# A change to a kernel

A Trainium2 kernel in raw Bass. Each change is traced through the code before it is run; then its result is given, and at the end why.

## The inputs

The reference program's inputs, by name, type and shape:

~~~text
x: float32 [8, 256, 512]
cond_2048: float32 [8, 512]
L0_cond_Wq: float32 [256, 256]
L0_cond_Wk: float32 [256, 256]
L0_cond_Wv: float32 [256, 256]
L0_cond_b: float32 [1]
L0_ffn_gate_W_packed: int32 [4096, 256]
L0_ffn_gate_scales: float32 [4096, 16]
L0_ffn_up_W_packed: int32 [4096, 256]
L0_ffn_up_scales: float32 [4096, 16]
L0_ffn_down_W_packed: int32 [512, 2048]
L0_ffn_down_scales: float32 [512, 128]
~~~

## The kernel

This version passes the check below. Parts that the changes do not touch are left out, as marked.

~~~python
from contextlib import ExitStack
import concourse.bass as bass
import numpy as np
from concourse import mybir
P = 128
B, C, T = 8, 256, 512
F = 4096
NHEAD, DH = 16, 16
CK = C // P
TT = T // P
BLOCK = 32
QUADS = NHEAD // 4
UNIT_HEADS = P // DH
HALF = 64
SLOTS = NHEAD // 2
SEED_ROW = 48
MAX_ROW = 51
STACK_ROWS = 53
SEED_Q = 1024.0
MASK_K = 32768.0
MAX_K = 16.0
SCORE_SCALE = DH ** -0.5
Y_SCALE = 64.0
W_SCALE = 64.0
I_SCALE = 64.0
CODE_SCALE = 2.0 ** 6
UNITS = F // P
GROUP = 4
CHUNKS = B * C // 512
STEPS = CHUNKS * UNITS
RING = 2 * GROUP
IN_RING = GROUP + 1
AHEAD_UNITS = 3
LAST_CHUNK = (CHUNKS - 1) * UNITS
LAST_SHARED = LAST_CHUNK // GROUP - 1
SOLO = 2
PAIRS = UNITS // 2
PAIR_RING = 3
BLOCKS = 7
A11, A12, A22, S3, S4, S1, S2 = range(BLOCKS)
B11, B21, B22, T1, T2, T3, T4 = range(BLOCKS)
PRODUCTS = ((A11, B11), (A12, B21), (S2, T2), (S1, T1), (S3, T3), (S4, B22), (A22, T4))
C11, C12, C21, C22 = range(4)
SUMS_AT, SUMS_TURN, SUMS_END = 30 * 8, 31, 94
HALVED = 4
WORDS = 2 * P + 2 * P + 256
DQ_STEPS = 3
STACK_DMAS = 10
MAX_DMAS = 2
def build(nc, x, mask, bias, wq, wk, wv, packed, scales, out):
    f32, f16, f8, u32 = mybir.dt.float32, mybir.dt.float16, mybir.dt.float8e4, mybir.dt.uint32
    ALU, ACT, AX = mybir.AluOpType, mybir.ActivationFunctionType, mybir.AxisListType
    ctx = ExitStack()
    with ctx:
        def sb(name, shape, dt):
            return ctx.enter_context(nc.sbuf_tensor(name, shape, dt))
        def ps(name, shape, dt):
            return ctx.enter_context(nc.psum_tensor(name, shape, dt))
        def sem(name):
            return ctx.enter_context(nc.semaphore(name))
# ... lines 61 to 72 left out
        f_dram = nc.dram_tensor("w_whole", [UNITS, P, 2, 512], f32, kind="Internal").ap()
        s_dram = nc.dram_tensor("w_sums", [PAIRS, P, 4, 2, 512], f16, kind="Internal").ap()
        w_dram = nc.dram_tensor("w_parts", [UNITS, P, 2, 2, WORDS], f16, kind="Internal").ap()
        big = sb("big", [P, 8192], f32)
        p_exp = big[:, :].rearrange("p (k e i q) -> p k e i q", k=TT, e=2, i=2)
        p_new = big[:, 0:2048].rearrange("p (n e q) -> p n e q", n=2, e=2)
        p_half = big[:, 2048:8192].bitcast(f16).rearrange("p (s c e i q) -> p s c e i q", s=3, c=2, e=2, i=2)
        pair_c = big[:, 0:4096].rearrange("p (r m n t) -> p r m n t", r=2, m=2, n=4)
        u2 = big[:, 4096:4608].rearrange("p (m t) -> p m t", m=2)
        pair_in = [big[:, 4608 + i * 1536:6144 + i * 1536].bitcast(f16).rearrange("p (r w) -> p r w", r=PAIR_RING)
                   for i in range(2)]
        acc = sb("acc", [P, 4, T], f32)
        stack = NHEAD * T
        wide = sb("wide", [P, 3 * stack], f16)
        q_stack = wide[:, 0:stack].rearrange("p (b s q) -> p b s q", b=2, q=T)
        k_stack = wide[:, stack:2 * stack].rearrange("p (b s q) -> p b s q", b=2, q=T)
        fast_w = [store[:, 0:BLOCKS * 1024].rearrange("p (n a w) -> p n a w", n=BLOCKS, a=2) for store in (
            dq[:, 0:BLOCKS * 512].bitcast(f16), wide[:, 0:BLOCKS * 1024], wide[:, BLOCKS * 1024:2 * BLOCKS * 1024])]
        v_words = TT * NHEAD * 32
        v_rows = wide[:, 2 * stack:2 * stack + 2 * v_words].bitcast(f32).rearrange(
            "p (u n d) -> p u n d", u=2, n=TT * UNIT_HEADS)
        v_half = wide[:, 2 * stack:2 * stack + 2 * v_words].rearrange(
            "p (u n c d) -> p u n c d", u=2, n=TT * UNIT_HEADS, c=2)
        parts = wide[:, 2 * stack + 2 * v_words:].rearrange("p (u n q) -> p u n q", u=2, q=T)
        qk = [[[parts[:, u, 2 * s + i, :] for i in range(2)] for u in range(2)] for s in range(2)]
# ... lines 98 to 101 left out
        gelu = sb("gelu", [P, 2, T], f32)
        inter = sb("inter", [P, T], f32)
# ... lines 104 to 129 left out
        any_dram = nc.dram_tensor("any_keys", [B, 1], f32, kind="Internal").ap()
        seed_dram = nc.dram_tensor("seed_rows", [B, 3, T], f16, kind="Internal").ap()
        qk_dram = nc.dram_tensor("qk_parts", [2, 4, DH, UNIT_HEADS, T], f16, kind="Internal").ap()
        psum = ps("psum", [P, 8, 512], f32)
        p_av, p_misc = psum[:, 6, :], psum[:, 7, :]
        def part_bank(n):
            return psum[:, n % 4, :]
        def score_bank(b, i):
            return 2 * i if b < SOLO else 0
        def out_bank(j, r):
            return psum[:, 2 + r % 2 if j < LAST_SHARED else 4 + r, :]
# ... lines 141 to 195 left out
        s_f_s = sem("s_f_s")
        s_hi_s = sem("s_hi_s")
        s_lo_s = sem("s_lo_s")
        s_out = sem("s_out")
        t_step = sem("t_step")
        fast_in = [sem(f"fast_in{i}") for i in range(PAIR_RING)]
        part_mm = sem("part_mm")
        part_kept = sem("part_kept")
        part_sum = sem("part_sum")
        pair_gelu = sem("pair_gelu")
        pair_inter = sem("pair_inter")
        pair_hi = sem("pair_hi")
        pair_lo = sem("pair_lo")
        gate_mm = sem("gate_mm")
        up_mm = sem("up_mm")
        gelu_s = sem("gelu_s")
        inter_s = sem("inter_s")
        in_hi_s = sem("in_hi_s")
        in_lo_s = sem("in_lo_s")
        sum_mm = sem("sum_mm")
# ... lines 216 to 220 left out
        AHEAD = 10
        PLAN = (
# ... lines 223 to 231 left out
        SHARED_PLAN = (
# ... lines 233 to 241 left out
        WORK = ("Q0", "K0", "Q1", "K1", "V0", "V1")
# ... lines 243 to 262 left out
        def of_batch(b, g):
            return (b, g) if g < 4 else (b + 1, g - 4)
        def of_side(side, g):
            return side if g < 4 else 1 - side
        def head_of(g, e, i):
            return 8 * (g // 2) + 4 * e + 2 * (g % 2) + i
        def v_at(g, e, i, k):
            h = head_of(g, e, i)
            return h // UNIT_HEADS, UNIT_HEADS * k + h % UNIT_HEADS
        def attention():
            for b in range(B):
                yield b, 0, "any", None
                for g in range(QUADS):
                    for step, arg in plan(g, b == 0, b == B - 1, b >= SOLO):
                        yield b, g, step, arg
            for step in "| A2 | A3 | AO | | Y | YN | |".split():
                yield B, 0, step, None
        def ffn(c):
            for u in range(UNITS * c, UNITS * (c + 1)):
                for step in ("G0", "G1", "G2", "G3", "U0", "U1", "U2", "U3"):
                    yield u, step, None
                if u >= GROUP and u % GROUP == 0:
                    for r in range(4):
                        for i in range(GROUP):
                            yield u, "D", (u // GROUP - 1, r, i)
        def last_chunk():
            late = []
            for r in range(PAIRS):
# ... lines 291 to 293 left out
                            yield r - 1, late.pop(0), None
                        yield r, "product", (n, m)
                    if (r, n) == (0, 1):
                        for row in range(4):
                            for i in range(GROUP):
                                yield r, "D", (LAST_SHARED, row, i)
                late = ["gelu", "inter", "halves"]
                if r % 2 == 0 and r > 0:
                    for row in range(4):
                        for i in range(GROUP):
                            if i == 1 and late:
                                yield r, late.pop(0), None
                            yield r, "D", (LAST_SHARED + r // 2, row, i)
            for step in late:
                yield PAIRS - 1, step, None
            for i in range(GROUP):
                for row in range(4):
                    yield PAIRS, "D", (STEPS // GROUP - 1, row, i)
        def schedule():
            steps = list(attention())
            ready = []
# ... lines 315 to 338 left out
        def wait_from(eng, sem, value):
            if not isinstance(value, int) or value > 0:
                eng.wait_ge(sem, value)
        def wait_apart(eng, spare, sem, value):
            eng.wait_ge(sem, value)
            eng.reg_mov(spare, 0)
        def half_slot(b, g, k):
            return (4 * (4 * (b - HALVED) + g) + k) % 3
        def v_slice(u):
            return v_half[:, u]
        def group_free(eng, n):
            wait_from(eng, sum_mm, 4 * (n // GROUP - 1))
        def pair(value):
            return float(np.array([value, value], np.float16).view(np.float32)[0])
        def load_x(sp, b):
            sp.dma_start(x_in, x[b].rearrange("(k p) t -> p k t", p=P)).then_inc(x_loaded, 16)
        def load_unit(sp, n):
            wait_from(sp, w_f_s, n - 1)
            sp.dma_start(dq_nibbles[:, n % 2, 1], packed[n]).then_inc(dq_in[n % 2], 16)
            sp.dma_start(dq_scales[:, n % 2],
                         scales[n].unsqueeze(1).broadcast_to([8, 16, WORDS])).then_inc(dq_in[n % 2], 16)
        def spill_unit(sp, n):
            sp.wait_ge(w_lo_s, n + 1)
            sp.dma_start(w_dram[n], w_ring[:, n % RING]).then_inc(w_out[n % RING], 16)
        def reload_unit(sp, n):
            group_free(sp, n)
            if n < UNITS + RING:
                sp.wait_ge(w_out[n % RING], 16 * (UNITS // RING))
            if n < LAST_CHUNK:
                sp.dma_start(w_ring[:, n % RING], w_dram[n % UNITS]).then_inc(w_in[n % RING], 16)
            else:
                sp.dma_start(w_ring[:, n % RING, :, :, 512:WORDS], w_dram[n % UNITS, :, :, :, 512:WORDS]).then_inc(
                    w_in[n % RING], 16)
        def spill_whole(sp, n):
            sp.wait_ge(w_f_s, n + 1)
            sp.dma_start(f_dram[n], dq_w[:, :, 0:512]).then_inc(f_out, 16)
        def load_pair(sp, p):
            if p == 0:
                sp.wait_ge(w_lo_s, UNITS)
            else:
                sp.wait_ge(s_lo_s, 2 * p)
            sp.wait_ge(f_out, 16 * UNITS)
            for i in range(2):
                for h in range(2):
                    sp.dma_start(pair_w[:, i, h].rearrange("p (e w) -> p e w", e=2),
                                 f_dram[2 * p + i, :, :, 256 * h:256 * h + 256]).then_inc(pair_w_in, 16)
        def spill_sums(sp, p, i):
            sp.wait_ge(s_lo_s, 2 * p + i + 1)
            sp.dma_start(s_dram[p, :, 2 * i:2 * i + 2], s_half[:, i]).then_inc(s_out, 16)
        def load_fast(sp, r):
            if r == 0:
                sp.wait_ge(s_f_s, 4 * PAIRS)
            elif r < PAIR_RING:
                sp.wait_ge(score_mm, 8 * 4 * B)
            else:
                sp.wait_ge(part_mm, len(PRODUCTS) * (r - PAIR_RING + 1))
            sp.wait_ge(s_out, 32 * PAIRS)
            slot = fast_w[r % PAIR_RING]
            for block, n, h in ((A11, 2 * r, 0), (A12, 2 * r, 1), (A22, 2 * r + 1, 1)):
                sp.dma_start(slot[:, block].rearrange("p a (e w) -> p (a e) w", e=2),
                             w_dram[n, :, :, :, 256 * h:256 * h + 256].rearrange("p a e w -> p (a e) w")).then_inc(
                                 fast_in[r % PAIR_RING], 16)
            sp.dma_start(slot[:, S3:BLOCKS], s_dram[r]).then_inc(fast_in[r % PAIR_RING], 16)
        def weight_sums(pool, p, n):
            even, odd = pair_w[:, 0], pair_w[:, 1]
            if n == 0:
                wait_apart(pool, pool_spare, pair_w_in, 64 * p + 64)
            else:
                wait_apart(pool, pool_spare, s_f_s, 4 * p + n)
            dst, a, b, op = ((even[:, 0], even[:, 0], odd[:, 0], ALU.subtract),
                             (s_sums[:, 1], odd[:, 1], even[:, 0], ALU.subtract),
                             (even[:, 1], even[:, 1], s_sums[:, 1], ALU.subtract),
                             (s_sums[:, 0], odd[:, 0], odd[:, 1], ALU.add))[n]
            nc.gpsimd.tensor_tensor(dst, a, b, op).then_inc(s_f_s, 1)
        def sums_of(i):
            return s_sums if i else pair_w[:, 0]
        def sums_hi(act, p, i):
            act.wait_ge(s_f_s, 4 * p + 4)
            wait_from(act, s_out, 32 * p)
            nc.scalar.activation(s_half[:, i, :, 0], sums_of(i), ACT.Copy, scale=CODE_SCALE * W_SCALE).then_inc(s_hi_s, 1)
        def sums_lo(dve, p, i):
            dve.wait_ge(s_hi_s, 2 * p + i + 1)
            nc.vector.scalar_tensor_tensor(out=s_half[:, i, :, 1], in0=sums_of(i), scalar=CODE_SCALE * W_SCALE,
                                           in1=s_half[:, i, :, 0], op0=ALU.mult, op1=ALU.subtract).then_inc(s_lo_s, 1)
        def quad_of(y, g):
            return y[:, :, g // 2 * P:g // 2 * P + P].rearrange(
                "p t (e l c) -> p t e l c", e=2, l=2)[:, :, :, g % 2, :]
        def sums_turn(u, step):
            at = 8 * u + 4 * (step[0] == "U") + int(step[1:]) - SUMS_AT if step != "D" else -1
            return divmod(at, SUMS_TURN) if 0 <= at < SUMS_TURN * (PAIRS + 1) and u < SUMS_END else (None, None)
        def store_rows(sp, c):
            for r in range(4):
                sp.wait_ge(acc_add, 4 * ((c + 1) * UNITS // GROUP - 1) + r + 1)
                sp.dma_start(out[(4 * c + r) * P:(4 * c + r + 1) * P, :], acc[:, r, :]).then_inc(stored, 16)
        def load_rows(sp, c):
            wait_from(sp, stored, 64 * c)
            sp.dma_start(acc[:, :, :], x.rearrange("b (k p) t -> p (b k) t", p=P)[:, 4 * c:4 * c + 4, :]).then_inc(acc_in, 16)
        def store_qk(sp, b, u, side):
            sp.wait_ge(qk_lo, 4 * b + 2 * u + side + 1)
            for n in (2 * side, 2 * side + 1):
                sp.dma_start(qk_dram[u, n].rearrange("r h q -> h r q"), parts[:, u, n]).then_inc(qk_out[u], 16)
# ... lines 440 to 450 left out
        def fill_stack(sp, b, side, u, again):
            sp.wait_ge(qk_out[u], 64 * b + 64)
            if again:
                sp.wait_ge(score_mm, 32 * (b - 2) + 16 * u + 16)
            for e in range(2):
                fill_half(sp, b, side, u, e)
        def move_max(sp, b, side, g):
            sp.wait_ge(max_lo_s, 4 * b + g + 1)
            for i in range(2):
                sp.dma_start(q_stack[MAX_ROW + i::HALF, side, 2 * g:2 * g + 2, :].rearrange(
                    "e h (t q) -> e (h t) q", q=P), max_rows[i][:, :]).then_inc(max_in, 16)
        def weight_f(pool, n):
            pool.wait_ge(dq_step, DQ_STEPS * n + DQ_STEPS)
            wait_from(pool, w_lo_s, n)
            wait_from(pool, f_out, 16 * n)
            nc.gpsimd.tensor_tensor(dq_w, dq_code.bitcast(f8),
                                    dq_scales[:, n % 2].unsqueeze(1).broadcast_to([P, 2, WORDS]),
                                    ALU.mult).then_inc(w_f_s, 1)
        def weight_hi(act, n):
            if n >= RING:
                group_free(act, n)
                act.wait_ge(w_out[n % RING], 16 * (n // RING))
            act.wait_ge(w_f_s, n + 1)
            nc.scalar.activation(w_ring[:, n % RING, 0], dq_w, ACT.Copy,
                                 scale=CODE_SCALE * W_SCALE).then_inc(w_hi_s, 1)
        def weight_lo(dve, n):
            dve.wait_ge(w_hi_s, n + 1)
            nc.vector.scalar_tensor_tensor(out=w_ring[:, n % RING, 1], in0=dq_w, scalar=CODE_SCALE * W_SCALE,
                                           in1=w_ring[:, n % RING, 0], op0=ALU.mult,
                                           op1=ALU.subtract).then_inc(w_lo_s, 1)
# ... lines 481 to 496 left out
        def _(sp):
# ... lines 498 to 522 left out
            for kind, b, g, step, arg in schedule():
                if kind == "ffn":
# ... lines 525 to 533 left out
                    elif step == "U0" and c and u % UNITS == 1:
                        store_rows(sp, c - 1)
                    elif step == "G2" and c and u % UNITS == 2:
                        load_rows(sp, c)
                    elif step == "U3" and u + AHEAD_UNITS < UNITS:
                        spill_whole(sp, u + AHEAD_UNITS)
                    elif step == "G1" and u == SUMS_END:
                        load_fast(sp, 0)
                    p, at = sums_turn(u, step)
                    if at == 8 and p < PAIRS:
                        load_pair(sp, p)
                    elif at == 1 and p > 0:
                        spill_sums(sp, p - 1, 0)
# ... lines 547 to 578 left out
        def _(pool):
# ... lines 580 to 590 left out
            def split_y(b, g):
                q = 4 * b + g
                if b >= 4:
                    pool.wait_ge(up_mm, UNITS * (b // 2 - 1))
                wait_apart(pool, pool_spare, y_norm, q + 1)
                if b == B - 1:
                    split_sums(q, g)
                    return
                hi, lo = (quad_of(y[:, :, b % 4 * C:b % 4 * C + C], g) for y in (y_hi, y_lo))
                f = y_f[:, :, :].rearrange("p t (e c) -> p t e c", e=2)
                nc.gpsimd.tensor_copy(hi, f).then_inc(y_hi_s, 1)
                wait_apart(pool, pool_spare, y_hi_s, q + 1)
                nc.gpsimd.tensor_tensor(lo, f, hi, ALU.subtract).then_inc(y_lo_s, 1)
            def split_sums(q, g):
# ... lines 605 to 621 left out
                wait_apart(pool, pool_spare, t_step, done + 8)
            def sums_low(g):
                t_hi, t_lo = (quad_of(part, g) for part in t_parts)
                wait_apart(pool, pool_spare, y_hi_s, 4 * (B - 1) + g + 1)
                nc.gpsimd.tensor_tensor(t_lo, t_f.rearrange("p n k (e c) -> p (n k) e c", e=2), t_hi,
                                        ALU.subtract).then_inc(y_lo_s, 1)
            def x_low(b):
                pool.wait_ge(x_hi_s, b + 1)
                nc.gpsimd.tensor_tensor(x_parts[1], x_in, x_parts[0],
                                        ALU.subtract).then_inc(x_lo_s, 1)
            def p_high(b, g, k, i):
                kk = 4 * (4 * b + g) + k
                pool.wait_ge(av_done, kk - 2)
                wait_apart(pool, pool_spare, exp_done, 2 * kk + i + 1)
                nc.gpsimd.tensor_copy(p_half[:, half_slot(b, g, k), 0, :, i], p_new[:, i]).then_inc(p_hi_s, 1)
            def clear_v(u):
                wait_apart(pool, pool_spare, av_done, 16 * (HALVED - 1) + 8 * u + 8)
                nc.gpsimd.memset(v_slice(u)[:, :, 0, DH:32], 0.0).then_inc(v_cleared, 1)
                wait_apart(pool, pool_spare, v_cleared, u + 1)
                nc.gpsimd.memset(v_slice(u)[:, :, 0, DH:DH + 1], 1.0 / Y_SCALE).then_inc(v_summed, 1)
            x_low(0)
            def inter_low(u):
                wait_apart(pool, pool_spare, in_hi_s, u + 1)
                nc.gpsimd.tensor_tensor(in_lo[:, u % IN_RING, :], inter[:, :], in_hi[:, u % IN_RING, :],
                                        ALU.subtract).then_inc(in_lo_s, 1)
            for kind, b, g, step, arg in schedule():
                if kind == "ffn":
# ... lines 649 to 652 left out
                        weight_f(pool, u + AHEAD_UNITS)
                    p, at = sums_turn(u, step)
                    if p != PAIRS and at in (18, 20, 22, 24):
                        weight_sums(pool, p, (at - 18) // 2)
                elif kind == "fast":
                    if (b, step, arg) == (0, "product", (1, 0)):
                        inter_low(LAST_CHUNK - 1)
                    elif step == "halves":
                        wait_apart(pool, pool_spare, pair_hi, b + 1)
                        nc.gpsimd.tensor_tensor(pair_in[1][:, b % PAIR_RING], pair_c[:, b % 2, 1].rearrange("p n t -> p (n t)"),
                                                pair_in[0][:, b % PAIR_RING], ALU.subtract).then_inc(pair_lo, 1)
                elif step == "YN":
                    split_y(*((b, g - 1) if g else (b - 1, 3)))
                    if b == B:
                        sums_low(3)
                elif step == "A0" and b == B - 1 and g:
                    sums_low(g - 1)
                elif step == "XH":
                    x_low(b + 1)
                elif step[0] == "S" and b >= HALVED:
                    p_high(b, g, int(step[1]), int(step[2]))
# ... lines 674 to 678 left out
        def _(act):
            def qk_part(b, side, u, first, bank):
                n = 4 * b + 2 * u + side
                if not first:
                    act.wait_ge(qk_out[u], 64 * b)
                    if side == 0 and u == 0:
                        act.wait_ge(any_set, b + 1)
                act.wait_ge(qk_proj, n + 1)
                scale = (1.0 if first else 1.0 / W_SCALE) if side else any_now[:, :]
                nc.scalar.activation(qk[side][u][0], bank, ACT.Copy, scale=scale).then_inc(qk_hi, 1)
# ... lines 689 to 699 left out
            def x_high(b):
                act.wait_ge(x_loaded, 16 * b + 16)
                wait_from(act, v_proj, 2 * b)
                nc.scalar.copy(x_parts[0], x_in).then_inc(x_hi_s, 1)
            def max_part(b, g, first):
                q = 4 * b + g
                act.wait_ge(max_t, q + 1)
                if not (first and g == 0):
                    act.wait_ge(max_in, 16 * MAX_DMAS * q)
                nc.scalar.activation(max_rows[0][:, :], p_misc[0:16, 0:P], ACT.Copy,
                                     scale=-1.0 / MAX_K).then_inc(max_hi_s, 1)
# ... lines 711 to 730 left out
            max_part(0, 0, True)
            def sums_high(g):
                act.wait_ge(t_step, 8 * g + 8)
                nc.scalar.copy(quad_of(t_parts[0], g), t_f.rearrange("p n k (e c) -> p (n k) e c", e=2)).then_inc(y_hi_s, 1)
            def copy_av(q):
                act.wait_ge(av_done, 4 * q + 4)
                wait_from(act, y_t, q)
                nc.scalar.copy(av_sb[:, :], p_av).then_inc(av_out, 1)
            def gelu_part(u):
                act.wait_ge(gate_mm, u + 1)
                wait_from(act, inter_s, u - 1)
                nc.scalar.activation(gelu[:, u % 2, :], psum[:, 2, :], ACT.Gelu_apprx_tanh,
                                     scale=1.0 / (Y_SCALE * W_SCALE)).then_inc(gelu_s, 1)
            def inter_high(u):
                act.wait_ge(inter_s, u + 1)
                if u >= IN_RING:
                    act.wait_ge(sum_mm, 4 * ((u - IN_RING) // GROUP + 1))
                nc.scalar.copy(in_hi[:, u % IN_RING, :], inter[:, :]).then_inc(in_hi_s, 1)
            for kind, b, g, step, arg in schedule():
                if kind == "ffn":
# ... lines 751 to 758 left out
                    if p != PAIRS and at in (28, 30):
                        sums_hi(act, p, (at - 28) // 2)
                    continue
                if kind == "fast":
                    c = pair_c[:, b % 2]
                    if (b, step, arg) == (0, "product", (0, 0)):
                        inter_high(LAST_CHUNK - 1)
                    elif step == "product" and arg == (0, 1):
                        act.wait_ge(part_mm, len(PRODUCTS) * b + 1)
                        wait_from(act, pair_lo, b - 1)
                        nc.scalar.copy(c[:, :, C22], part_bank(len(PRODUCTS) * b).rearrange(
                            "p (m t) -> p m t", m=2)).then_inc(part_kept, 1)
                    elif step == "gelu":
                        act.wait_ge(part_sum, len(PRODUCTS) * b + len(PRODUCTS))
                        nc.scalar.activation(c[:, 0], c[:, 0], ACT.Gelu_apprx_tanh,
                                             scale=1.0 / (Y_SCALE * W_SCALE)).then_inc(pair_gelu, 1)
                    elif step == "halves":
                        act.wait_ge(pair_inter, b + 1)
                        if b >= PAIR_RING:
                            act.wait_ge(sum_mm, 4 * (LAST_SHARED + 1 + (b - PAIR_RING) // 2 + 1))
                        nc.scalar.copy(pair_in[0][:, b % PAIR_RING], c[:, 1].rearrange("p n t -> p (n t)")).then_inc(pair_hi, 1)
                    continue
                q, first = 4 * b + g, b == 0
                if step[0] == "S":
                    k, i = int(step[1]), int(step[2])
                    act.wait_ge(score_mm, 8 * q + 2 * k + i + 1)
                    wait_from(act, av_done, 4 * q - 3 + k)
# ... lines 786 to 792 left out
                    nc.scalar.activation(p_exp[:, k, :, i], psum[:, bank:bank + 2, :], ACT.Exp,
                                         scale=SCORE_SCALE).then_inc(exp_done, 1)
                elif step == "AO":
                    copy_av(q - 1)
                elif step == "A0" and b == B - 1 and g:
                    sums_high(g - 1)
                elif step == "YN" and b == B:
                    sums_high(3)
                elif step == "MH":
                    max_part(*of_batch(b, g + 1), False)
                elif step == "MV":
                    nb, ng = of_batch(b, g + 1)
                    move_max(act, nb, of_side(b % 2, g + 1), ng)
                elif step[0:2] in WORK and step[2] == "h":
# ... lines 807 to 816 left out
        def _(dve):
# ... lines 818 to 823 left out
            nc.vector.reduce_max(any_b, mask_b, AX.X).then_inc(dve_own, 1)
            nc.vector.tensor_scalar(mask_s, mask_b, 1.0, MASK_K, ALU.subtract, ALU.mult).then_inc(dve_own, 1)
            nc.vector.tensor_scalar(bias_s, bias_b, 1.0 / (SCORE_SCALE * SEED_Q), None, ALU.mult).then_inc(dve_own, 1)
            dve.wait_ge(dve_own, 3)
            nc.vector.tensor_scalar(seed[:, 0, :], mask_s, any_b, None, ALU.mult).then_inc(dve_own, 1)
            nc.vector.tensor_scalar(bias_s, bias_s, any_b, None, ALU.mult).then_inc(dve_own, 1)
            dve.wait_ge(dve_own, 5)
            nc.vector.tensor_copy(bias_hi, bias_s).then_inc(dve_own, 1)
            dve.wait_ge(dve_own, 6)
            nc.vector.tensor_tensor(bias_lo, bias_s, bias_hi, ALU.subtract).then_inc(dve_own, 1)
            nc.vector.tensor_scalar(mask_s, mask_b, 0.0, None, ALU.mult).then_inc(dve_own, 1)
            dve.wait_ge(dve_own, 8)
            nc.vector.tensor_scalar(seed[:, 1, :], mask_s, bias_hi, None, ALU.add).then_inc(setup, 1)
            nc.vector.tensor_scalar(seed[:, 2, :], mask_s, bias_lo, None, ALU.add).then_inc(setup, 1)
            def qk_part(b, side, u, bank, first):
                n = 4 * b + 2 * u + side
                dve.wait_ge(qk_hi, n + 1)
                scale = (1.0 if first else 1.0 / W_SCALE) if side else any_now[:, :]
                nc.vector.scalar_tensor_tensor(out=qk[side][u][1], in0=bank, scalar=scale, in1=qk[side][u][0],
                                               op0=ALU.mult, op1=ALU.subtract).then_inc(qk_lo, 1)
            def reduce_maximum(b, g, n):
                q = 4 * b + g
                if n == 0:
                    wait_from(dve, max_t, q - 1)
                dve.wait_ge(max_mm, 16 * q + n + 1)
                column = 8 * (n % 2) + n // 2
                nc.vector.reduce_max(maxima[:, g % 2, column:column + 1], psum[:, 4 + n % 2, :], AX.X).then_inc(max_red, 1)
            def reduce_pair(b, g, n, bank):
                q = 4 * b + g
                if n == 0:
                    wait_from(dve, max_t, q - 1)
                dve.wait_ge(max_mm, 16 * q + n + 2)
                nc.vector.reduce_max(maxima[:, g % 2, n // 2:n // 2 + 9:8], psum[:, bank:bank + 2, :],
                                     AX.X).then_inc(max_red, 2)
            def max_part(b, g):
                q = 4 * b + g
                dve.wait_ge(max_hi_s, q + 1)
                nc.vector.scalar_tensor_tensor(out=max_rows[1][:, :], in0=p_misc[0:16, 0:P], scalar=-1.0 / MAX_K,
                                               in1=max_rows[0][:, :], op0=ALU.mult,
                                               op1=ALU.subtract).then_inc(max_lo_s, 1)
            def normalise(q):
                dve.wait_ge(y_t, q + 1)
                nc.vector.reciprocal(y_rec[:, :, :], y_rows[:, :, :, DH]).then_inc(y_rec_s, 1)
                dve.wait_ge(y_rec_s, q + 1)
                wait_from(dve, y_lo_s, q)
                nc.vector.tensor_tensor(y_f[:, :, :].rearrange("p k (h d) -> p k h d", h=4), y_rows[:, :, :, 0:DH],
                                        y_rec[:, :, :].unsqueeze(3).broadcast_to([P, TT, 4, DH]),
                                        ALU.mult).then_inc(y_norm, 1)
# ... lines 872 to 886 left out
            def inter_part(u):
                dve.wait_ge(gelu_s, u + 1)
                dve.wait_ge(up_mm, u + 1)
                wait_from(dve, in_lo_s, u)
                nc.vector.scalar_tensor_tensor(out=inter[:, :], in0=psum[:, 3, :],
                                               scalar=I_SCALE / (Y_SCALE * W_SCALE),
                                               in1=gelu[:, u % 2, :], op0=ALU.mult, op1=ALU.mult).then_inc(inter_s, 1)
            def add_rows(j, r):
                dve.wait_ge(sum_mm, 4 * j + r + 1)
                if j % (UNITS // GROUP) == 0:
                    dve.wait_ge(acc_in, 16 * (j // (UNITS // GROUP)) + 16)
                else:
                    dve.wait_ge(acc_add, 4 * (j - 1) + r + 1)
                nc.vector.scalar_tensor_tensor(out=acc[:, r, :], in0=out_bank(j, r), scalar=1.0 / (I_SCALE * W_SCALE),
                                               in1=acc[:, r, :], op0=ALU.mult, op1=ALU.add).then_inc(acc_add, 1)
            def sum_part(r, n):
                c, at = pair_c[:, r % 2], len(PRODUCTS) * r
                bank = part_bank(at + n).rearrange("p (m t) -> p m t", m=2)
                dve.wait_ge(part_mm, at + n + 1)
                if n == 1:
                    dve.wait_ge(part_kept, r + 1)
                else:
                    dve.wait_ge(part_sum, at + {2: 1, 3: 2, 4: 3, 5: 5, 6: 6}[n])
                if n == 2:
                    nc.vector.tensor_tensor(u2, bank, c[:, :, C22], ALU.add).then_inc(part_sum, 1)
                    return
                if n == 4:
                    nc.vector.tensor_tensor(c[:, :, C21], bank, u2, ALU.add).then_inc(part_sum, 1)
                dst, src = {1: (C11, C22), 3: (C12, None), 4: (C22, C12), 5: (C12, C12), 6: (C21, C21)}[n]
                nc.vector.tensor_tensor(c[:, :, dst], bank, u2 if src is None else c[:, :, src], ALU.add).then_inc(part_sum, 1)
            def p_low(b, g, k, i):
                kk = 4 * (4 * b + g) + k
                dve.wait_ge(p_hi_s, 2 * (kk - 16 * HALVED) + i + 1)
                dve.wait_ge(av_done, kk - 2)
                slot = p_half[:, half_slot(b, g, k), :, :, i]
                nc.vector.tensor_tensor(slot[:, 1], p_new[:, i], slot[:, 0], ALU.subtract).then_inc(p_lo_s, 1)
            def v_low(b, u):
                dve.wait_ge(v_hi_s, 2 * (b - HALVED) + u + 1)
                nc.vector.scalar_tensor_tensor(out=v_slice(u)[:, :, 1, 0:DH],
                                               in0=p_misc.rearrange("p (n d) -> p n d", d=DH),
                                               scalar=1.0 / W_SCALE, in1=v_slice(u)[:, :, 0, 0:DH],
                                               op0=ALU.mult, op1=ALU.subtract).then_inc(v_ready, 1)
            late = None
            for kind, b, g, step, arg in schedule():
# ... lines 931 to 947 left out
                elif kind == "fast":
                    if step == "D" and arg[2] == GROUP - 1:
                        add_rows(arg[0], arg[1])
                    elif step == "product" and arg[0] and arg[1]:
                        sum_part(b, arg[0])
                    elif step == "inter":
                        c = pair_c[:, b % 2]
                        dve.wait_ge(pair_gelu, b + 1)
                        nc.vector.scalar_tensor_tensor(out=c[:, 1], in0=c[:, 1], scalar=I_SCALE / (Y_SCALE * W_SCALE),
                                                       in1=c[:, 0], op0=ALU.mult, op1=ALU.mult).then_inc(pair_inter, 1)
                elif step == "any":
                    if b < B - 1:
                        nc.vector.tensor_copy(any_now[:, :], any_key[:, b + 1:b + 2]).then_inc(any_set, 1)
                elif step == "m":
                    if b < SOLO:
                        reduce_maximum(*of_batch(b, arg[0]), arg[1])
# ... lines 964 to 978 left out
        def _(pe):
            def first_qk(side, u, bank):
                for k in range(CK):
                    last = nc.tensor.matmul(bank, w_proj[side][:, k, u * P:(u + 1) * P], x_in[:, k, :],
                                            start=(k == 0), stop=(k == CK - 1))
                last.then_inc(qk_proj, 1)
            def first_v():
                for t in range(TT):
                    for k in range(CK):
                        last = nc.tensor.matmul(p_misc[:, t * P:(t + 1) * P], x_in[:, k, t * P:(t + 1) * P],
                                                w_proj[2][:, k, 0:P], start=(k == 0), stop=(k == CK - 1))
                last.then_inc(v_proj, 1)
            def project_qk(side, u, k):
                for n, (i, j) in enumerate(((0, 0), (0, 1), (1, 0))):
                    last = nc.tensor.matmul(p_misc, w_parts[side][i][:, k, u * P:(u + 1) * P], x_parts[j][:, k, :],
                                            start=(k == 0 and n == 0), stop=(k == CK - 1 and n == 2))
                if k == CK - 1:
                    last.then_inc(qk_proj, 1)
# ... lines 997 to 1005 left out
            def max_tile(b, side, g, n, bank):
                if n == 0:
                    pe.wait_ge(stack_in[g // 2], 16 * STACK_DMAS * b + 16 * STACK_DMAS)
                e, i, t = n % 2, n // 8, n // 2 % 4
                rows, s = slice(HALF * e, HALF * e + MAX_ROW), 2 * g + i
                nc.tensor.matmul(psum[:, bank + e, :], q_stack[rows, side, s, t * P:(t + 1) * P],
                                 k_stack[rows, side, s, :], start=True, stop=True).then_inc(max_mm, 1)
            def early_tile(g, n):
                if (g, n) == (0, 2):
                    pe.wait_ge(qk_lo, 4)
                if n % 2 == 0:
                    wait_from(pe, max_red, 16 * g + n - 2)
                max_tile(0, 0, g, n, 4 - n // 2 % 2 * 2)
            def lone_tile(b, side, g, n):
                pe.wait_ge(max_red, 16 * (4 * b + g) + n - 1)
                max_tile(b, side, g, n, 4)
            def tile_pair(b, side, g, n):
                pe.wait_ge(max_red, 16 * (4 * b + g) + n)
                max_tile(b, side, g, n, 4)
                max_tile(b, side, g, n + 1, 4)
            def transpose_maxima(b, g):
                pe.wait_ge(max_red, 16 * (4 * b + g) + 16)
                nc.tensor.transpose(p_misc[0:16, 0:P], maxima[:, g % 2, :], ident[:, :]).then_inc(max_t, 1)
# ... lines 1029 to 1068 left out
            def transpose_y(q):
                pe.wait_ge(av_out, q + 1)
                for t in range(TT):
                    last = nc.tensor.transpose(p_av[:, t * P:(t + 1) * P], av_sb[:, t * P:(t + 1) * P], ident[:, :])
                last.then_inc(y_t, 1)
# ... lines 1074 to 1087 left out
            def three_products(dst, u, m, k):
                w, c = w_ring[:, u % RING], u // UNITS % 2
                cols = slice((k // 2 * 2 + m) * P, (k // 2 * 2 + m) * P + P)
                hi, lo = (y[:, k, 512 * c:512 * c + 512] for y in (y_hi, y_lo))
                nc.tensor.matmul(dst, w[:, 0, k % 2, cols], hi, start=(k == 0), stop=False)
                nc.tensor.matmul(dst, w[:, 0, k % 2, cols], lo, start=False, stop=False)
                return nc.tensor.matmul(dst, w[:, 1, k % 2, cols], hi, start=False, stop=(k == TT - 1))
            def wait_bank(u, used, freed):
                if u > GROUP and u % GROUP == 1:
                    pe.wait_ge(acc_add, 4 * (u // GROUP - 1) + used + 3)
                else:
                    wait_from(pe, freed, u)
# ... lines 1100 to 1111 left out
            def up(u, k):
                if k == 0:
                    wait_bank(u, 1, inter_s)
                last = three_products(psum[:, 3, :], u, 1, k)
                if k == TT - 1:
                    last.then_inc(up_mm, 1)
            def down(j, r, i):
                u = GROUP * j + i
                if r == 0 and j <= LAST_SHARED:
                    pe.wait_ge(in_lo_s, u + 1)
                elif r == 0:
                    for n in (u - u % 2, u - u % 2 + 1):
                        pe.wait_ge(w_in[n % RING], 16 * (n // RING - UNITS // RING) + 16)
                    pe.wait_ge(pair_lo, (u - LAST_CHUNK) // 2 + 1)
                if i == 0:
                    if j == LAST_SHARED and r == 2:
                        pe.wait_ge(y_norm, 4 * B)
                    if j > LAST_SHARED:
                        pe.wait_ge(acc_add, 4 * (j - 1) + r + 1)
                    elif j < LAST_SHARED:
                        if r < 2:
                            pe.wait_ge((gelu_s, inter_s)[r], GROUP * j + GROUP + 1)
                        else:
                            pe.wait_ge(acc_add, 4 * j + r - 1)
                slot = u % RING - u % 2
                w_hi, w_lo = (w_ring[:, slot:slot + 2, p, u % 2, 4 * P:4 * P + 256] for p in range(2))
                dst, rows = out_bank(j, r), slice(r * P, (r + 1) * P)
                if j <= LAST_SHARED:
                    v_hi, v_lo = (v[:, u % IN_RING, rows] for v in (in_hi, in_lo))
                else:
                    n = (u - LAST_CHUNK) // 2 % PAIR_RING
                    v_hi, v_lo = (v[:, n, T * (u % 2):T * (u % 2) + T][:, rows] for v in pair_in)
                nc.tensor.matmul(dst, v_hi, w_hi, start=(i == 0), stop=False)
                nc.tensor.matmul(dst, v_hi, w_lo, start=False, stop=False)
                last = nc.tensor.matmul(dst, v_lo, w_hi, start=False, stop=(i == GROUP - 1))
                if i == GROUP - 1:
                    last.then_inc(sum_mm, 1)
            def product(r, n, m):
                t = len(PRODUCTS) * r + n
                if m == 0:
                    if n == 0:
                        pe.wait_ge(fast_in[r % PAIR_RING], 64 * (r // PAIR_RING) + 64)
                    if t < 2:
                        pe.wait_ge(exp_done, 32 * B)
                    if t == 2:
                        pe.wait_ge(y_lo_s, 4 * B)
                    if t < 2:
                        pe.wait_ge(y_lo_s, 4 * (B - 1))
                    elif t < 4:
                        pe.wait_ge((gelu_s, inter_s)[t - 2], LAST_CHUNK)
                    elif (t - 4) % len(PRODUCTS) == 0:
                        pe.wait_ge(part_kept, (t - 4) // len(PRODUCTS) + 1)
                    else:
                        q, k = divmod(t - 4, len(PRODUCTS))
                        pe.wait_ge(part_sum, len(PRODUCTS) * q + {1: 1, 2: 2, 3: 3, 4: 5, 5: 6, 6: 7}[k])
                block, moving = PRODUCTS[n]
                dst = part_bank(t)[:, C * m:C * m + C]
# ... lines 1169 to 1231 left out
def by_parity(a, axis):
    shape = a.shape
    a = a.reshape(*shape[:axis], shape[axis] // 256, 128, 2, *shape[axis + 1:])
    return a.swapaxes(axis + 1, axis + 2).reshape(shape)
def kernel(**inputs):
# ... lines 1237 to 1240 left out
    def ffn_units(gate, up, down):
        r = gate.shape[0] // 2
        gu = np.stack([a.reshape(2, r, F // P, P).transpose(2, 1, 0, 3) for a in (gate, up)], axis=3).reshape(F // P, r, 4 * P)
        d = down.reshape(F // 256, r, 2, 256).transpose(0, 2, 1, 3).reshape(F // P, r, 256)
        return np.ascontiguousarray(np.concatenate([gu, d], axis=2))
# ... lines 1246 to 1260 left out
    args = {k: nc.dram_tensor(k, v.shape, mybir.dt.from_np(v.dtype), kind="ExternalInput").ap()
            for k, v in arrays.items()}
    out = nc.dram_tensor("out", (B * C, T), mybir.dt.float32, kind="ExternalOutput").ap()
# ... lines 1264 to 1268 left out
~~~

## The check

Each version is built for the chip and then run in the instruction-level simulator with its race detector on. The run must end, and the outputs must be finite and agree with the reference within bounds. A version can fail by a data race, a semaphore race, a deadlock, NaN or inf, wrong values, a read of memory that it has not written, or a refusal by the build. The simulator fills memory that was never written with NaN and refuses most reads of bytes that still belong to an earlier tile.

## Change 1, to the kernel above

~~~diff
--- before.py
+++ after.py
@@ -36,12 +36,13 @@
 SOLO = 2
 PAIRS = UNITS // 2
 PAIR_RING = 3
+INTER_RING = 4
 BLOCKS = 7
 A11, A12, A22, S3, S4, S1, S2 = range(BLOCKS)
 B11, B21, B22, T1, T2, T3, T4 = range(BLOCKS)
 PRODUCTS = ((A11, B11), (A12, B21), (S2, T2), (S1, T1), (S3, T3), (S4, B22), (A22, T4))
 C11, C12, C21, C22 = range(4)
-SUMS_AT, SUMS_TURN, SUMS_END = 30 * 8, 31, 94
+SUMS_AT, SUMS_TURN, SUMS_END = 31 * 8, 31, 94
 HALVED = 4
 WORDS = 2 * P + 2 * P + 256
 DQ_STEPS = 3
@@ -79,8 +80,6 @@
         p_half = big[:, 2048:8192].bitcast(f16).rearrange("p (s c e i q) -> p s c e i q", s=3, c=2, e=2, i=2)
         pair_c = big[:, 0:4096].rearrange("p (r m n t) -> p r m n t", r=2, m=2, n=4)
         u2 = big[:, 4096:4608].rearrange("p (m t) -> p m t", m=2)
-        pair_in = [big[:, 4608 + i * 1536:6144 + i * 1536].bitcast(f16).rearrange("p (r w) -> p r w", r=PAIR_RING)
-                   for i in range(2)]
         acc = sb("acc", [P, 4, T], f32)
         stack = NHEAD * T
         wide = sb("wide", [P, 3 * stack], f16)
@@ -88,6 +87,8 @@
         k_stack = wide[:, stack:2 * stack].rearrange("p (b s q) -> p b s q", b=2, q=T)
         fast_w = [store[:, 0:BLOCKS * 1024].rearrange("p (n a w) -> p n a w", n=BLOCKS, a=2) for store in (
             dq[:, 0:BLOCKS * 512].bitcast(f16), wide[:, 0:BLOCKS * 1024], wide[:, BLOCKS * 1024:2 * BLOCKS * 1024])]
+        pair_in = [wide[:, (2 * BLOCKS + i * INTER_RING) * 1024:(2 * BLOCKS + (i + 1) * INTER_RING) * 1024].rearrange(
+            "p (r w) -> p r w", r=INTER_RING) for i in range(2)]
         v_words = TT * NHEAD * 32
         v_rows = wide[:, 2 * stack:2 * stack + 2 * v_words].bitcast(f32).rearrange(
             "p (u n d) -> p u n d", u=2, n=TT * UNIT_HEADS)
@@ -199,6 +200,7 @@
         s_out = sem("s_out")
         t_step = sem("t_step")
         fast_in = [sem(f"fast_in{i}") for i in range(PAIR_RING)]
+        fast_sums = [sem(f"fast_sums{i}") for i in range(PAIR_RING)]
         part_mm = sem("part_mm")
         part_kept = sem("part_kept")
         part_sum = sem("part_sum")
@@ -297,15 +299,22 @@
                         for row in range(4):
                             for i in range(GROUP):
                                 yield r, "D", (LAST_SHARED, row, i)
-                late = ["gelu", "inter", "halves"]
-                if r % 2 == 0 and r > 0:
+                    if (r, n) == (PAIRS - 1, 5):
+                        yield r, "gelu", 0
+                if r == PAIRS - 1:
+                    for step, half in (("inter", 0), ("gelu", 1), ("halves", 0), ("inter", 1), ("halves", 1)):
+                        yield r, step, half
+                else:
+                    late = ["gelu", "inter", "halves"]
+                if r % 2 == 0 and 0 < r < PAIRS - 2:
                     for row in range(4):
                         for i in range(GROUP):
                             if i == 1 and late:
                                 yield r, late.pop(0), None
                             yield r, "D", (LAST_SHARED + r // 2, row, i)
-            for step in late:
-                yield PAIRS - 1, step, None
+            for row in range(4):
+                for i in range(GROUP):
+                    yield PAIRS, "D", (STEPS // GROUP - 2, row, i)
             for i in range(GROUP):
                 for row in range(4):
                     yield PAIRS, "D", (STEPS // GROUP - 1, row, i)
@@ -387,18 +396,18 @@
             sp.dma_start(s_dram[p, :, 2 * i:2 * i + 2], s_half[:, i]).then_inc(s_out, 16)
         def load_fast(sp, r):
             if r == 0:
-                sp.wait_ge(s_f_s, 4 * PAIRS)
+                sp.wait_ge(s_lo_s, 2 * PAIRS)
             elif r < PAIR_RING:
                 sp.wait_ge(score_mm, 8 * 4 * B)
             else:
                 sp.wait_ge(part_mm, len(PRODUCTS) * (r - PAIR_RING + 1))
-            sp.wait_ge(s_out, 32 * PAIRS)
             slot = fast_w[r % PAIR_RING]
             for block, n, h in ((A11, 2 * r, 0), (A12, 2 * r, 1), (A22, 2 * r + 1, 1)):
                 sp.dma_start(slot[:, block].rearrange("p a (e w) -> p (a e) w", e=2),
                              w_dram[n, :, :, :, 256 * h:256 * h + 256].rearrange("p a e w -> p (a e) w")).then_inc(
                                  fast_in[r % PAIR_RING], 16)
-            sp.dma_start(slot[:, S3:BLOCKS], s_dram[r]).then_inc(fast_in[r % PAIR_RING], 16)
+            sp.wait_ge(s_out, 32 * PAIRS)
+            sp.dma_start(slot[:, S3:BLOCKS], s_dram[r]).then_inc(fast_sums[r % PAIR_RING], 16)
         def weight_sums(pool, p, n):
             even, odd = pair_w[:, 0], pair_w[:, 1]
             if n == 0:
@@ -423,6 +432,11 @@
         def quad_of(y, g):
             return y[:, :, g // 2 * P:g // 2 * P + P].rearrange(
                 "p t (e l c) -> p t e l c", e=2, l=2)[:, :, :, g % 2, :]
+        def part_of(half):
+            return slice(None) if half is None else slice(2 * half, 2 * half + 2)
+        def in_slot(i, r, half):
+            v = pair_in[i][:, r % INTER_RING].rearrange("p (n t) -> p n t", n=4)
+            return v[:, part_of(half)]
         def sums_turn(u, step):
             at = 8 * u + 4 * (step[0] == "U") + int(step[1:]) - SUMS_AT if step != "D" else -1
             return divmod(at, SUMS_TURN) if 0 <= at < SUMS_TURN * (PAIRS + 1) and u < SUMS_END else (None, None)
@@ -537,7 +551,7 @@
                         load_rows(sp, c)
                     elif step == "U3" and u + AHEAD_UNITS < UNITS:
                         spill_whole(sp, u + AHEAD_UNITS)
-                    elif step == "G1" and u == SUMS_END:
+                    elif step == "U2" and u == SUMS_END - 1:
                         load_fast(sp, 0)
                     p, at = sums_turn(u, step)
                     if at == 8 and p < PAIRS:
@@ -656,15 +670,14 @@
                         weight_sums(pool, p, (at - 18) // 2)
                 elif kind == "fast":
                     if (b, step, arg) == (0, "product", (1, 0)):
+                        sums_low(3)
                         inter_low(LAST_CHUNK - 1)
-                    elif step == "halves":
+                    elif step == "halves" and arg is None:
                         wait_apart(pool, pool_spare, pair_hi, b + 1)
-                        nc.gpsimd.tensor_tensor(pair_in[1][:, b % PAIR_RING], pair_c[:, b % 2, 1].rearrange("p n t -> p (n t)"),
-                                                pair_in[0][:, b % PAIR_RING], ALU.subtract).then_inc(pair_lo, 1)
+                        nc.gpsimd.tensor_tensor(in_slot(1, b, None), pair_c[:, b % 2, 1], in_slot(0, b, None),
+                                                ALU.subtract).then_inc(pair_lo, 1)
                 elif step == "YN":
                     split_y(*((b, g - 1) if g else (b - 1, 3)))
-                    if b == B:
-                        sums_low(3)
                 elif step == "A0" and b == B - 1 and g:
                     sums_low(g - 1)
                 elif step == "XH":
@@ -762,6 +775,7 @@
                 if kind == "fast":
                     c = pair_c[:, b % 2]
                     if (b, step, arg) == (0, "product", (0, 0)):
+                        sums_high(3)
                         inter_high(LAST_CHUNK - 1)
                     elif step == "product" and arg == (0, 1):
                         act.wait_ge(part_mm, len(PRODUCTS) * b + 1)
@@ -769,14 +783,14 @@
                         nc.scalar.copy(c[:, :, C22], part_bank(len(PRODUCTS) * b).rearrange(
                             "p (m t) -> p m t", m=2)).then_inc(part_kept, 1)
                     elif step == "gelu":
-                        act.wait_ge(part_sum, len(PRODUCTS) * b + len(PRODUCTS))
-                        nc.scalar.activation(c[:, 0], c[:, 0], ACT.Gelu_apprx_tanh,
+                        act.wait_ge(part_sum, len(PRODUCTS) * b + (6 if arg == 0 else 7))
+                        nc.scalar.activation(c[:, 0, part_of(arg)], c[:, 0, part_of(arg)], ACT.Gelu_apprx_tanh,
                                              scale=1.0 / (Y_SCALE * W_SCALE)).then_inc(pair_gelu, 1)
                     elif step == "halves":
-                        act.wait_ge(pair_inter, b + 1)
-                        if b >= PAIR_RING:
-                            act.wait_ge(sum_mm, 4 * (LAST_SHARED + 1 + (b - PAIR_RING) // 2 + 1))
-                        nc.scalar.copy(pair_in[0][:, b % PAIR_RING], c[:, 1].rearrange("p n t -> p (n t)")).then_inc(pair_hi, 1)
+                        act.wait_ge(pair_inter, b + 1 + (arg == 1))
+                        if b >= INTER_RING:
+                            act.wait_ge(sum_mm, 4 * (LAST_SHARED + 1 + (b - INTER_RING) // 2 + 1))
+                        nc.scalar.copy(in_slot(0, b, arg), c[:, 1, part_of(arg)]).then_inc(pair_hi, 1)
                     continue
                 q, first = 4 * b + g, b == 0
                 if step[0] == "S":
@@ -796,8 +810,6 @@
                     copy_av(q - 1)
                 elif step == "A0" and b == B - 1 and g:
                     sums_high(g - 1)
-                elif step == "YN" and b == B:
-                    sums_high(3)
                 elif step == "MH":
                     max_part(*of_batch(b, g + 1), False)
                 elif step == "MV":
@@ -952,9 +964,14 @@
                         sum_part(b, arg[0])
                     elif step == "inter":
                         c = pair_c[:, b % 2]
-                        dve.wait_ge(pair_gelu, b + 1)
-                        nc.vector.scalar_tensor_tensor(out=c[:, 1], in0=c[:, 1], scalar=I_SCALE / (Y_SCALE * W_SCALE),
-                                                       in1=c[:, 0], op0=ALU.mult, op1=ALU.mult).then_inc(pair_inter, 1)
+                        n = part_of(arg)
+                        dve.wait_ge(pair_gelu, b + 1 + (arg == 1))
+                        nc.vector.scalar_tensor_tensor(out=c[:, 1, n], in0=c[:, 1, n], scalar=I_SCALE / (Y_SCALE * W_SCALE),
+                                                       in1=c[:, 0, n], op0=ALU.mult, op1=ALU.mult).then_inc(pair_inter, 1)
+                    elif step == "halves" and arg is not None:
+                        dve.wait_ge(pair_hi, b + 1 + arg)
+                        nc.vector.tensor_tensor(in_slot(1, b, arg), pair_c[:, b % 2, 1, part_of(arg)], in_slot(0, b, arg),
+                                                ALU.subtract).then_inc(pair_lo, 1)
                 elif step == "any":
                     if b < B - 1:
                         nc.vector.tensor_copy(any_now[:, :], any_key[:, b + 1:b + 2]).then_inc(any_set, 1)
@@ -1122,7 +1139,7 @@
                 elif r == 0:
                     for n in (u - u % 2, u - u % 2 + 1):
                         pe.wait_ge(w_in[n % RING], 16 * (n // RING - UNITS // RING) + 16)
-                    pe.wait_ge(pair_lo, (u - LAST_CHUNK) // 2 + 1)
+                    pe.wait_ge(pair_lo, (u - LAST_CHUNK) // 2 + 1 + (u == STEPS - 1))
                 if i == 0:
                     if j == LAST_SHARED and r == 2:
                         pe.wait_ge(y_norm, 4 * B)
@@ -1139,7 +1156,7 @@
                 if j <= LAST_SHARED:
                     v_hi, v_lo = (v[:, u % IN_RING, rows] for v in (in_hi, in_lo))
                 else:
-                    n = (u - LAST_CHUNK) // 2 % PAIR_RING
+                    n = (u - LAST_CHUNK) // 2 % INTER_RING
                     v_hi, v_lo = (v[:, n, T * (u % 2):T * (u % 2) + T][:, rows] for v in pair_in)
                 nc.tensor.matmul(dst, v_hi, w_hi, start=(i == 0), stop=False)
                 nc.tensor.matmul(dst, v_hi, w_lo, start=False, stop=False)
@@ -1150,7 +1167,9 @@
                 t = len(PRODUCTS) * r + n
                 if m == 0:
                     if n == 0:
-                        pe.wait_ge(fast_in[r % PAIR_RING], 64 * (r // PAIR_RING) + 64)
+                        pe.wait_ge(fast_in[r % PAIR_RING], 48 * (r // PAIR_RING) + 48)
+                    if n == 2:
+                        pe.wait_ge(fast_sums[r % PAIR_RING], 16 * (r // PAIR_RING) + 16)
                     if t < 2:
                         pe.wait_ge(exp_done, 32 * B)
                     if t == 2:
~~~

### Trace

1. The hunks in order.
 - Constants: `INTER_RING = 4` is new, and `SUMS_AT` goes from 240 to 248.
 - `pair_in` leaves `big` for `wide`, with four slots of 1024 f16 for each of the two parts.
 - New semaphores `fast_sums[0..2]`.
 - `last_chunk`: pair 15 gets half steps with arg 0 and 1; D group 30 moves behind all products.
 - `load_fast`: first wait is `s_lo_s`; the `s_out` wait moves behind three DMAs; the sums DMA signals `fast_sums`.
 - `part_of` and `in_slot` are new.
 - `load_fast(0)` moves from G1 of unit 94 to U2 of unit 93.
 - Pool: `sums_low(3)` moves into the fast part; "halves" only for arg None.
 - ACT: `sums_high(3)` moves; gelu and halves take half views.
 - DVE: "inter" takes halves; a new "halves" step increments `pair_lo`.
 - PE: `pair_lo` wait gets one more at the last unit; slot modulo is 4; `product` waits on 48 and on `fast_sums`.

2. Does the new `pair_in` overlap a live buffer? Slot 2 of `fast_w` is elements 7168 to 14336 of `wide`. `pair_in[0]` is 14336 to 18432 and `pair_in[1]` is 18432 to 22528; `wide` has 24576. The overlapped bytes are the tail of `k_stack`, the V store and part of `parts`. ACT's first write waits through `pair_inter`, `pair_gelu` and `part_sum` 7 for pair 0's products. Product 2 has `pe.wait_ge(y_lo_s, 4 * B)`, which lies behind every AV matmul through `y_norm`. The last `parts` readers are DMAs that `fill_stack` waits for by `qk_out`, ahead of the stack that PE reads. Closed on the printed waits.

3. Is the ring of four refilled too early? For b = 4, slot 0 held pair 0, which group 24 reads (`LAST_SHARED` = 23). The wait is 4*(23+1+0+1) = 100, the end of group 24. For b = 9: (9-4)//2 = 2, giving 108, group 26, which reads pairs 4 and 5. For b = 15: 120, group 29, pairs 10 and 11. Group 29 is issued at r = 12, so moving group 30 to the end makes no cycle here.

4. Do the split load counts fit? Each `load_fast` puts 3*16 = 48 on `fast_in` and 16 on `fast_sums`. Products 0 and 1 use A11 and A12; product 2 is the first to use a sum block and waits 16*(r//3)+16. A refill waits `part_mm` for the slot's last products, so no wait on these two has a later load's increments available. The counts agree.

5. Can `load_fast(0)` overwrite bytes in use or block its own queue? U2 of unit 93 gives 744+6-248 = 502, so turn 16, at 6. The three A DMAs write `dq[:, 0:1536]`; `s_lo_s` 32 covers the readers of `pair_w` and `s_sums`. Where `s_half` lies, and at which turn its second spill is issued, is left out. No fault can be rested on that.

6. Does moving `sums_high(3)` and `sums_low(3)` close a cycle? ACT waits `t_step` 32 at product (0,0), supplied by Pool's `split_y` at YN. Pool waits `y_hi_s` 32 at product (1,0), supplied by ACT just before. PE needs `y_lo_s` 32 only at t = 2, and 28 before that. This holds if YN precedes the fast steps; `schedule` is partly left out, so the place of YN is unseen.

7. The half steps of pair 15. `part_sum` grows by 1, 1, 1, 2, 1, 1 for n = 1 to 6. At count 6, n = 5 has finished C12, and C11 was finished at n = 1, so `part_of(0)` = 0:2 is complete for gate and up. Product 6 then writes only C21. Counts: `pair_gelu` 16 and 17, `pair_inter` 16 and 17, `pair_hi` 16 and 17. ACT runs gelu 0, gelu 1, halves 0, halves 1; DVE runs inter 0, halves 0, inter 1, halves 1. No cycle. Shapes are [P, 2, 256] on both sides, and half 0 is the first 512 elements of the slot, matching `T * (u % 2)`.

8. Who increments `pair_lo` now? Pool, for pairs 0 to 14: `elif step == "halves" and arg is None`, ending at 15. DVE, for pair 15, twice: `dve.wait_ge(pair_hi, b + 1 + arg)` then `.then_inc(pair_lo, 1)`. PE waits 15 at units 124 and 125, 16 at 126, 17 at 127, always as totals. Must Pool's fifteenth increment precede DVE's first?

9. Search for that order. DVE halves 0 follows `pair_hi` 16, from ACT halves 0, which waits `pair_inter` 16 and `sum_mm` 120. `sum_mm` 120 is group 29, whose PE waits reach `pair_lo` 12. Going back on ACT, the C22 copy of pair 15 has `wait_from(act, pair_lo, b - 1)`, value 14, which is Pool's pair 13. DVE's sums of pair 15 wait `part_mm`, `part_kept`, `part_sum`; PE's products wait on `fast_in`, `fast_sums`, `part_kept`, `part_sum`. Pool's pair 14 work waits only `pair_hi` 15, and its only waiter is PE in group 31.

10. Could another ordering arise in PE's own D steps? Group 30 (units 120 to 123) waits 13 and 14, and it comes after the products, so it orders nothing before DVE's increments. The ring wait of pair 15 concerns pair 11, and the `pair_c` half of pair 14 is half 0, while pair 15 uses half 1. No path remains in the printed waits.

11. Consequence by count. With Pool at 14 and DVE halves 0 done, `pair_lo` is 15, so PE's wait for unit 124 passes although Pool may still be writing pair 14's low part in slot 14%4 = 2. With DVE at two and Pool at 14, the wait for 16 passes too. The engines run unsynchronised apart from semaphores, as the Trainium skill's architecture overview states. Before the change Pool alone incremented `pair_lo`, so one queue's order fixed the meaning of each value. Likely timing has Pool finish pair 14 well before, so values need not suffer, but the wait is ambiguous.

12. Weighing. The unseen places in steps 5 and 6 stay open without evidence of a fault. The firm finding is `pair_lo`: increments from Pool and DVE that nothing orders, with PE waits at 15 and 16 that different sets can meet. A detector that checks which increments can meet a wait should report this ahead of any value error. The reads of `pair_in[1]` behind it are the second form of the same fault. The forecast is a semaphore race on `pair_lo`.

Verdict before the run: it fails with a semaphore race (chance of passing: 17 in 100).

### Result

The version failed with a semaphore race.

~~~text
SemaphoreRace: PE (I-17329) waits for semaphore $191 pair_lo >= 15, which can be met by Pool (I-2558) (incremented it to 15) and also by DVE (I-7657) (incremented it to 16), DVE (I-7661) (incremented it to 17): on hardware the wait may pass after either.
~~~

## Trying a fix

Steps 8 to 11 found it: Pool (I-2558) brings `pair_lo` to 15, DVE (I-7657, I-7661) to 16 and 17, and PE (I-17329) waits for 15. DVE's new "halves" step must follow Pool's pair 14; a wait there orders both increments and keeps the split.

~~~diff
--- before.py
+++ after.py
@@ -971,4 +971,5 @@
                     elif step == "halves" and arg is not None:
                         dve.wait_ge(pair_hi, b + 1 + arg)
+                        dve.wait_ge(pair_lo, b + arg)
                         nc.vector.tensor_tensor(in_slot(1, b, arg), pair_c[:, b % 2, 1, part_of(arg)], in_slot(0, b, arg),
                                                 ALU.subtract).then_inc(pair_lo, 1)
~~~

DVE now waits for `pair_lo` 15, which only Pool's fifteen increments can supply, and then for 16 before its second. Both DVE increments therefore follow what PE's wait for 15 counts. Pool's pair 14 needs `pair_hi` 15 and DVE's earlier "inter", likely issued among pair 15's products, so no cycle is expected. All totals stay the same. The remaining risk is a second fault behind this message, in left-out lines. Chance of passing: 86 in 100.

The patched version passed the check.

The run confirms that DVE's waits order its increments behind Pool's fifteenth; nothing was run on a chip. The patch cures the race. The shared count needs this order, but the data do not. DVE's first subtraction writes another slot, yet now waits for Pool's pair 14, so that overlap is given up. At arg 1 the wait for 16 is DVE's own first increment, already behind Pool's. The place of pair 14's "inter" was a guess at left-out lines, marked likely.

## Why change 1 failed

By the detector's rule for a wait on a count, an increment that the wait did not count, but by which it could be met in place of a counted one, is safe only when it is ordered after the wait or after the increments that it counted. Before the change one engine's queue gave that order.

A chip could be harmed: engines synchronise only through semaphores, so a late Pool would let PE read pair 14's low part unfinished. Usual timing may hide it.

The trace in hindsight. The forecast was right. Steps 9 and 11 decided it, and both hold: the search found no path from Pool's last increment to DVE's first, and the count then lets 15 and 16 be reached without Pool's fifteenth increment.

Steps 5 and 6 rested on left-out lines: where `s_half` lies, when its second spill is issued, and the place of YN. The patched version keeps those lines and passed, which settles both doubts for the check.

To carry over. When part of a job moves to another engine, check every semaphore it still increments: if a wait on the total can be met by increments from both engines, each increment that a wait does not count, but by which it could be met in place of a counted one, must be ordered after that wait or after the increments that it counts.
